# A change to a kernel

A Trainium2 kernel in raw Bass. Each change is traced through the code before it is run; then its result is given, and at the end why.

## The inputs

From the reference program:

~~~python
kernel_name = 'mk_conv_attn_hybrid_d2_conv_nchw128_r2_8d187c'
~~~

The reference program's inputs, by name, type and shape:

~~~text
x: float32 [4, 64, 32, 32]
L0_conv_gamma: float32 [64]
L0_conv_beta: float32 [64]
L0_conv_W_in: float32 [256, 64]
L0_conv_conv_w: float32 [128, 1, 4]
L0_conv_conv_b: float32 [128]
L0_conv_W_x: float32 [36, 128]
L0_conv_W_dt: float32 [128, 4]
L0_conv_b_dt: float32 [128]
L0_conv_A_log: float32 [128, 16]
L0_conv_D_skip: float32 [128]
L0_conv_W_out: float32 [64, 128]
L0_conv_W_p: float32 [64, 64]
L0_conv_b_p: float32 [64]
L0_conv_s1: float32 [1]
L0_conv_s2: float32 [1]
L1_attn_Wq: float32 [64, 64]
L1_attn_Wk: float32 [64, 64]
L1_attn_Wv: float32 [64, 64]
L1_ffn_ffn_w1: float32 [33, 19, 64, 256]
L1_ffn_ffn_b1: float32 [33, 19, 256]
L1_ffn_ffn_w2: float32 [33, 19, 256, 64]
L1_ffn_ffn_b2: float32 [33, 19, 64]
L1_ffn_wq: float32 [33, 19, 64, 64]
L1_ffn_wk: float32 [33, 19, 64, 64]
L1_ffn_wv: float32 [33, 19, 64, 64]
L1_ffn_wo: float32 [33, 19, 64, 64]
L1_ffn_attn_mask: bool [33, 19]
L1_ffn_ffn_mask: bool [33, 19]
~~~

## The kernel

This version passes the check below. Parts that the changes do not touch are left out, as marked.

~~~python
import concourse.bass as bass
from concourse import mybir
from contextlib import ExitStack
FP32 = mybir.dt.float32
BF16 = mybir.dt.bfloat16
I32 = mybir.dt.int32
U32 = mybir.dt.uint32
U8 = mybir.dt.uint8
ALU = mybir.AluOpType
ACT = mybir.ActivationFunctionType
AX = mybir.AxisListType
B, C, L = 4, 64, 1024
DI, NS, DR = 128, 16, 4
NSEQ = 2 * B
NSTEP, NOPS, HID = 33, 19, 256
XW = L + 4
HALF = 512
T2C = 2 * L
VW = 66
EPS = 1e-5
SCALE = float(C) ** -0.5
IDN, PAIR, CEN, MEAN, CAUS, SELV, IOTA, PERM = 0, 128, 256, 384, 512, 640, 672, 744
# ... lines 23 to 38 left out
        def sem(name):
            return ctx.enter_context(nc.semaphore(tag + name))
# ... lines 41 to 58 left out
        for sem, count in counts:
            eng.sem_inc(sem, count)
    def prime_pe(self, pe):
        for sem, count in ((self.q_full, 4), (self.k_full, 4), (self.v_full, 4), (self.s_full, 2 * self.GRP),
                           (self.turned, 4 * self.GRP), (self.o_full, self.GRP)):
            pe.sem_inc(sem, count)
    def prime_act(self, act):
        for sem, count in ((self.q_out, 4), (self.v_act, 2), (self.p_done, 2 * self.GRP), (self.pts_act, 2 * self.GRP), (self.rb_out, self.GRP)):
            act.sem_inc(sem, count)
    def prime_dve(self, dve):
        for sem, count in ((self.k_out, 4), (self.v_dve, 2), (self.nm_done, 2 * self.GRP), (self.pts_dve, 2 * self.GRP),
                           (self.rc_done, self.GRP), (self.o_out, self.GRP)):
# ... lines 71 to 154 left out
    def pe_turn(self, pe, k, g, r):
        nc = self.nc
        pe.wait_ge(self.p_done, 2 * (self.GRP * k + g) + r + 1)
        if g == 0 and r == 0 and not self.causal:
            pe.wait_ge(self.q_out, 4 * k + 4)
            pe.wait_ge(self.k_out, 4 * k + 4)
        for h, (a, m) in enumerate(self.halves(g)):
            if r == 0 and not (self.small(g) and self.small(g - 1)):
                atleast(pe, self.pts_act, self.evacs_done(k, g))
            if r == 0 and self.small(g - 1):
                atleast(pe, self.pts_dve, self.evacs_done(k, g))
            if r == 1 and self.small(g):
                atleast(pe, self.pts_act, self.evacs_done(k, g))
            if r == 1 and not self.small(g):
                pe.wait_ge(self.pts_dve, self.evacs_done(k, g) + len(self.halves(g)))
            o = self.turn_start(g, r)
            for j in range(a, a + m, 128):
                last = nc.tensor.transpose(self.pt[:, o + j:o + j + 128], self.p[g % 2][r][:, j:j + 128],
                                           self.w["cst"][:, IDN:IDN + 128])
            last.then_inc(self.turned, 1)
    def pe_values(self, pe, k, g, early=None):
        nc, p, bank = self.nc, g // 8, (self.ob, self.rb)[g % 2]
# ... lines 177 to 271 left out
        bank = (self.ob, self.rb)[g % 2]
# ... lines 273 to 298 left out
def build_all(nc, w, inp, scr, out):
    ctx = ExitStack()
    with ctx:
        def sb(name, shape, dt=FP32):
# ... lines 303 to 305 left out
        def sem(name):
            return ctx.enter_context(nc.semaphore(name))
        POOLED = (1, 4, 6, 8, 10, 12, 14)
        NP = len(POOLED)
        NHH, NHC, NCC, NDA, NDB, LAG = 4, 3, 4, 3, 2, 3
        LAST, UNITS, SKIP_AT, AHEAD = NSEQ - 1, NS * NSEQ, 8, 1
        u2_all = sb("u2_all", [DI, 2 * L])
        u2 = [u2_all[:, i * L:(i + 1) * L] for i in range(2)]
# ... lines 314 to 318 left out
        dtu = [dtu_all[:, i * L:(i + 1) * L] for i in range(2)]
        yg = [sb(f"yg_{i}", [DI, L]) for i in range(2)]
        bc3 = [sb(f"bc3_{i}", [128, L], BF16) for i in range(2)]
        bcf = sb("bcf", [32, L])
        da = [sb(f"da_{i}", [DI, L]) for i in range(NDA)]
        hh_all = sb("hh_all", [DI, NHH * L])
        hh = [hh_all[:, i * L:(i + 1) * L] for i in range(NHH)]
        hc = [sb(f"hc_{i}", [DI, L]) for i in range(NHC)]
        cc = [sb(f"cc_{i}", [DI, L]) for i in range(NCC)]
        bb = [sb(f"bb_{i}", [DI, L]) for i in range(2 if NP else 0)]
        dbu = [sb(f"dbu_{i}", [DI, L]) for i in range(NDB if NP else 0)]
        ex, rl = sb("ex", [DI, L]), sb("rl", [DI, L])
        pb = [ps(f"pb_{i}", [DI, L]) for i in range(2)]
        px = [ps(f"px_{h}", [128, HALF]) for h in range(2)]
        py = ps("py", [DI, L])
# ... lines 334 to 336 left out
        px_full = [sem(f"px_full{h}") for h in range(2)]
        px_free = [sem(f"px_free{h}") for h in range(2)]
        u_done, hi_done, mid_done, lo_done, bcf_done = (
            sem("u_done"), sem("hi_done"), sem("mid_done"), sem("lo_done"), sem("bcf_done"))
        g_done, d_read, e_done, one_done, lost_done, ln_done, dt_done, dtu_done = (
            sem("g_done"), sem("d_read"), sem("e_done"), sem("one_done"), sem("lost_done"),
            sem("ln_done"), sem("dt_done"), sem("dtu_done"))
        scr_in = sem("scr_in")
        c_in = [sem(f"c_in{i}") for i in range(NCC)]
        bb_in = [sem(f"bb_in{i}") for i in range(2)]
        ident, xs = w["cst"][:, IDN:IDN + 128], w["xs"]
        def half(h):
            return slice(h * HALF, (h + 1) * HALF)
# ... lines 350 to 359 left out
        X, GATE, BC, BHI, BMID, DT, ADD = range(1, 8)
        def full(s, piece):
            if s == 0:
                return {X: 1, DT: 2, ADD: 3}[piece]
# ... lines 364 to 374 stand in the diff
            return full(2 * b + 3, ADD) + 1 if b < B - 1 else full_gate(LAST) + 1
        def freed(s):
            return 1 + 2 * (s - 1) + outs_before(s - 1) if s else 0
        def freed_out(b):
            return freed(2 * b + 3) + 2 if b < B - 1 else freed(NSEQ)
        cst = w["cst"]
        nat = gate[1][:, :].rearrange("p (s c) -> p s c", c=128)
        NCA, NCB, NBC, NO, NP_, NQ, NK, NV = range(8)
        nat2 = da[1][:, 0:512].rearrange("p (s c) -> p s c", c=128)
        win, win_gates = yg[0][:, 0:2 * C].rearrange("p (j c) -> p j c", j=2), yg[0][:, C:3 * C]
        nat_x, nat_dt, conv_w, a_log = da[1][0:DR, 512:640], yg[0][:, 256:260], yg[0][:, 260:264], yg[0][:, 264:280]
        vecs, svec = yg[0][0:6, 384:512], yg[0][0:2, 512:640]
        wdtT = yg[0][0:DR, 640:768]
        wpg, wpT = yg[0][:, 768:896], yg[0][:, 896:1024]
        sval = sb("sval", [2, 1])
        mixed_done, wp_out = sem("mixed_done"), sem("wp_out")
# ... lines 391 to 402 stand in the diff
        x_in = [sem(f"x_in{p}") for p in range(2)]
        scaled, turned, turn_out, s_spread, vec_used = sem("scaled"), sem("turned"), sem("turn_out"), sem("s_spread"), sem("vec_used")
        a_exp, stats_done, aggr_done, pair_done, gn_chain = (
            sem("a_exp"), sem("stats_done"), sem("aggr_done"), sem("pair_done"), sem("gn_chain"))
        gsd_done, grs_done, z0_done, dev_done, sq_done, var_done = (
            sem("gsd_done"), sem("grs_done"), sem("z0_done"), sem("dev_done"), sem("sq_done"), sem("var_done"))
# ... lines 409 to 415 stand in the diff
        xst, vv_at = w["xst"], (B + 2) * XW
# ... lines 417 to 436 left out
        def bank(t, h):
            return t[:, h * HALF:(h + 1) * HALF]
# ... lines 439 to 486 left out
        def run(eng, state, attend, feed, select=None):
# ... lines 488 to 521 left out
                    step()
# ... lines 523 to 528 stand in the diff
            if s == 0:
                pe.wait_ge(lo_set, h + 1)
                pe.wait_ge(hi_set, h + 1)
# ... lines 532 to 537 stand in the diff
        def pe_bc(pe, s, h):
            pe.wait_ge(u_done, 2 * s + h + 1)
# ... lines 540 to 552 stand in the diff
        def pe_bc_less_mid(pe, s, h):
            pe.wait_ge(mid_done, 2 * s + h + 1)
            nc.tensor.matmul(bc_at(s, h), w["less"][:, 1, :], bc3[s % 2][:, half(h)], start=False, stop=True,
                             skip_group_check=True).then_inc(px_full[h] if s else bc0_full[h], 1)
        def pe_dt(pe, s, h):
# ... lines 558 to 563 stand in the diff
            pe.wait_ge(ln_done, 2 * s + h + 1)
# ... lines 565 to 571 stand in the diff
                pe.wait_ge(px_free[h], freed(NSEQ))
# ... lines 573 to 575 left out
                last = nc.tensor.matmul(px[h][part(t), :], w["wg"][rows, q % 2, rows], xs[rows, at:at + HALF], start=True, stop=True)
# ... lines 577 to 587 left out
        def pe_sum(pe, u):
            if u < 0:
                return
            q, n = divmod(u, NS)
            pe.wait_ge(hc_done, u + 1)
# ... lines 593 to 603 stand in the diff
                                     start=False, stop=False, skip_group_check=True)
# ... lines 605 to 614 left out
        def pe_out_late(pe, b):
            to = part(b % 2)
            for r in range(2):
                pe.wait_ge(y_free, 2 * (2 * b + 1) + r + 1)
                for s in range(2):
                    for t in range(2):
                        last = nc.tensor.matmul(px[t][to, :], w["wo"][part(t), part(r)], yg[s][part(t), half(r)],
                                                start=False, stop=(r == 1 and s == 1), skip_group_check=True)
                        if r == 1 and s == 1:
# ... lines 624 to 640 stand in the diff
            if n == 2:
                pe.wait_ge(vec_in, 16 * 6)
            if n == 3:
                pe.wait_ge(act_w_in, 16 * 8)
            if n == WDT + 1:
                pe.wait_ge(mixed_done, 7)
            atleast(pe, turn_out, n - 1)
            if n == WDT:
                pe.wait_ge(turn_out, 4)
                nc.tensor.matmul(turn_at(n), nat_x, wdtT, start=True, stop=True).then_inc(turned, 1)
                return
            src, rows, to, _ = turns[n]
            if n == len(turns) - 1:
                pe.wait_ge(s_spread, 2)
# ... lines 655 to 680 stand in the diff
                if c < 2:
                    pe.wait_ge(g_done, 2 * LAST + c + 1)
# ... lines 683 to 693 left out
            nc.tensor.matmul(mid[c], w["wp"][:, :], w["xm2"][:, col(c)], start=True, stop=True).then_inc(map_full, 1)
# ... lines 695 to 701 left out
            nc.tensor.matmul(qk[c][0], w["wq1"][:, :], zq[:, col(c)], start=True, stop=True).then_inc(at.q_full, 1)
            nc.tensor.matmul(qk[c][1], w["wk1"][:, :], zq[:, col(c)], start=True, stop=True).then_inc(at.k_full, 1)
# ... lines 704 to 707 left out
                last = nc.tensor.matmul(v_at[m][:, j * 128:(j + 1) * 128], zq[:, g * 128:(g + 1) * 128], w["wv1"][:, :],
                                        start=True, stop=True)
# ... lines 710 to 809 left out
# ... lines 810 to 849 stand in the diff
                pe_b(pe, u + 1)
                pe_sum(pe, u - LAG)
                for h in range(2):
# ... lines 853 to 867 left out
                    if q % 2 == 0 and q > 0:
                        if n == 13 and h == 0:
                            pe_out_early(pe, q // 2 - 1)
                        if n == 14 and h == 0:
# ... lines 872 to 877 stand in the diff
            pe_first_pair(pe, NS)
# ... lines 879 to 949 left out
        def act_x(act, s, h):
            act.wait_ge(px_full[h], full(s, X))
            if s >= 2:
                act.wait_ge(hc_used, 2 * (NS * (s - 2) + SKIP_AT) + 2)
# ... lines 954 to 965 stand in the diff
        def act_lo(act, s, h):
            act.wait_ge(px_full[h], full(s, BMID))
# ... lines 968 to 970 left out
        def act_dt(act, s, h):
            act.wait_ge(px_full[h], full(s, DT))
            nc.scalar.activation(ex[:, half(h)], px[h][:, :], ACT.Abs, bias=w["bdt"][:, :])
            nc.scalar.activation(rl[:, half(h)], px[h][:, :], ACT.Relu, bias=w["bdt"][:, :]).then_inc(d_read, 1)
        def act_one(act, s, h):
            act.wait_ge(d_read, 2 * s + h + 1)
            nc.scalar.activation(ex[:, half(h)], ex[:, half(h)], ACT.Exp, scale=-1.0).then_inc(e_done, 1)
            act.wait_ge(e_done, 2 * s + h + 1)
            nc.scalar.activation(px[h][:, :], ex[:, half(h)], ACT.Identity, bias=w["mone"][:, :], scale=-1.0).then_inc(one_done, 1)
# ... lines 980 to 991 stand in the diff
            atleast(act, y_free, 2 * (q - 2) + h + 1)
            nc.scalar.activation(gate[q % 2][:, half(h)], px[h][:, :], ACT.Silu).then_inc(g_done, 1)
        def act_exp(act, u):
# ... lines 995 to 1004 left out
            else:
# ... lines 1006 to 1009 left out
                to = da[k % NDA]
# ... lines 1011 to 1016 stand in the diff
            act.sem_inc(px_free[h], 1)
# ... lines 1018 to 1078 left out
        def act_feed(act, k, ka, e, n, b):
            for c in range(NCH):
                for r in range(2):
                    act.wait_ge(z1_full, 4 * (NCH * k + c) + r + 1)
                    if r == 0:
                        act.wait_ge(z2_full, NCH * k + c - 1)
# ... lines 1085 to 1090 stand in the diff
            act.dma_start(nat_x, inp["W_x"][0:DR, :]).then_inc(act_w_in, 16)
            act.dma_start(nat_dt, inp["W_dt"]).then_inc(act_w_in, 16)
# ... lines 1093 to 1099 left out
            def square(p, h):
                act.wait_ge(dev_done, 2 * p + h + 1)
# ... lines 1102 to 1108 stand in the diff
            def group(p):
                act.wait_ge(gn_chain, 3 * p + 3)
                nc.scalar.activation(gdev[:, p:p + 1], gdev[:, p:p + 1], ACT.Ln, bias=w["eps"][:, :]).then_inc(gsd_done, 1)
                act.wait_ge(gsd_done, p + 1)
                nc.scalar.activation(grs[:, p:p + 1], gdev[:, p:p + 1], ACT.Exp, scale=-0.5).then_inc(grs_done, 1)
            def raised(h):
                act.wait_ge(zn_done, h + 1)
                if h == 0:
                    act.wait_ge(turn_out, 3)
                    act.wait_ge(pad_set, 1)
                nc.scalar.activation(xs[C:128, 4 + h * HALF:4 + (h + 1) * HALF], zn[0][0:C, half(h)], ACT.Identity,
                                     bias=w["bet"][0:C, :], scale=w["gam"][0:C, :]).then_inc(hi_set, 1)
# ... lines 1121 to 1149 stand in the diff
                q, n = divmod(u, NS)
# ... lines 1151 to 1154 left out
                for h in range(2):
                    if q < LAST:
# ... lines 1157 to 1169 left out
                        if n == 11 + h:
                            act_dt_out(act, q + 1, h)
                    if n == 2:
# ... lines 1173 to 1178 stand in the diff
                act_q(act, c)
# ... lines 1180 to 1237 left out
        def dve_lost(dve, s, h):
            dve.wait_ge(one_done, 2 * s + h + 1)
            nc.vector.scalar_tensor_tensor(ex[:, half(h)], px[h][:, :], 1.0, ex[:, half(h)],
                                           ALU.add, ALU.add).then_inc(lost_done, 1)
        def dve_dtu(dve, s, h):
# ... lines 1243 to 1258 stand in the diff
            else:
# ... lines 1260 to 1265 left out
            atleast(dve, hc_done, u - NHH + 1)
# ... lines 1267 to 1272 stand in the diff
                    for t in range(2):
                        dve.wait_ge(px_full[t], full_out(q // 2 - 1))
                nc.vector.tensor_tensor(yg[q % 2][:, half(h)], py[:, half(h)], gate[q % 2][:, half(h)], ALU.mult).then_inc(y_free, 1)
        def dve_turned(dve, n):
# ... lines 1277 to 1286 stand in the diff
            here = slice(p, p + 1)
            dve.wait_ge(pair_done, p + 1)
            nc.vector.tensor_tensor(gdev[:, here], mv[:, p, 0:1], pg[p][:, 0:1], ALU.subtract).then_inc(gn_chain, 1)
            nc.vector.tensor_copy(gm[:, here], pg[p][:, 0:1]).then_inc(gn_chain, 1)
            dve.wait_ge(gn_chain, 3 * p + 1)
            nc.vector.scalar_tensor_tensor(gdev[:, here], gdev[:, here], gdev[:, here], pg[p][:, 1:2], ALU.mult, ALU.add).then_inc(gn_chain, 1)
        def dve_normed(dve, p, h):
            dve.wait_ge(grs_done, p + 1)
            dve.wait_ge(gn_chain, 3 * p + 3)
            at = p * L + h * HALF
            nc.vector.tensor_scalar(z0[p][:, half(h)], w["xst"][:, at:at + HALF], gm[:, p:p + 1], grs[:, p:p + 1],
# ... lines 1298 to 1303 stand in the diff
            if h == 0:
                dve.wait_ge(turn_out, 3)
                dve.wait_ge(pad_set, 1)
            nc.vector.tensor_scalar(xs[0:C, 3 + h * HALF:3 + (h + 1) * HALF], zn[0][0:C, half(h)], w["gam"][0:C, :], w["bet"][0:C, :],
                                    ALU.mult, ALU.add).then_inc(lo_set, 1)
# ... lines 1309 to 1320 stand in the diff
            nc.vector.tensor_tensor(mid[c], mid[c], sd_at(c), ALU.mult).then_inc(za_done, 1)
            dve.wait_ge(za_done, c + 1)
            nc.vector.scalar_tensor_tensor(t1[:, col(c)], mid[c], w["bp"][:, :], xst[:, col(c)], ALU.add, ALU.add).then_inc(t1_done, 1)
# ... lines 1324 to 1420 left out
        @block.vector
# ... lines 1422 to 1428 stand in the diff
            dve.wait_ge(win_in, 16 * 3)
            for slot, lo, hi in ((NCA, 3, 2), (NCB, 1, 0)):
# ... lines 1431 to 1469 stand in the diff
                    dve_y(dve, q - 1)
# ... lines 1471 to 1480 stand in the diff
                dve_k(dve, c)
# ... lines 1482 to 1577 left out
        @block.gpsimd
# ... lines 1579 to 1584 stand in the diff
                pool.dma_start(sval[i:i + 1, :], inp[name].rearrange("(a c) -> a c", a=1)).then_inc(s_in, 16)
# ... lines 1586 to 1607 left out
            nc.gpsimd.tensor_scalar(w["less"][:, 0, :], cst[:, IDN:IDN + 128], -1.0, None, ALU.mult).then_inc(sel_done, 1)
# ... lines 1609 to 1622 stand in the diff
                for i, at in ((0, IDN + C * k), (1, PERM)):
                    for r in range(2):
                        nc.gpsimd.tensor_scalar(w["skip"][rows, i, C * r:C * r + C], cst[rows, at:at + C],
# ... lines 1626 to 1633 stand in the diff
                pool_drive(pool, u + 2)
# ... lines 1635 to 1686 left out
        def sp_b(sp, u):
# ... lines 1688 to 1692 left out
            atleast(sp, pooled_done, k - 1)
# ... lines 1694 to 1702 stand in the diff
            for i, name in ((0, "conv_b"), (1, "b_dt"), (2, "D_skip")):
                sp.dma_start(vecs[i:i + 1, :], inp[name].rearrange("(a d) -> a d", a=1)).then_inc(vec_in, 16)
            for i, name in ((3, "gamma"), (4, "beta"), (5, "b_p")):
# ... lines 1706 to 1728 stand in the diff
# ... lines 1729 to 1760 left out
        for name, shape in scan_only.items():
# ... lines 1762 to 1789 left out
    arrays, inp = {}, {}
# ... lines 1791 to 1802 left out
~~~

## The check

Each version is built for the chip and then run in the instruction-level simulator with its race detector on. The run must end, and the outputs must be finite and agree with the reference within bounds. A version can fail by a data race, a semaphore race, a deadlock, NaN or inf, wrong values, a read of memory that it has not written, or a refusal by the build. The simulator fills memory that was never written with NaN and refuses most reads of bytes that still belong to an earlier tile.

## Change 1, to the kernel above

~~~diff
--- before.py
+++ after.py
@@ -364,11 +364,6 @@
             return 3 + 7 * (s - 1) + outs_before(s - 1) + piece
         def bc_at(s, h):
             return px[h][:, :] if s else pb[1][:, h * HALF:(h + 1) * HALF]
-        def wait_bc(eng, s, h, piece):
-            if s:
-                eng.wait_ge(px_full[h], full(s, piece))
-            else:
-                eng.wait_ge(bc0_full[h], piece - GATE)
         def full_gate(q):
             return full(q + 1, GATE if q < LAST else X)
         def full_out(b):
@@ -391,12 +386,12 @@
         a_in, bc0_full = sem("a_in"), [sem(f"bc0_full{h}") for h in range(2)]
         stats, mv = sb("stats", [128, 2, 2, 6]), sb("mv", [128, 2, 2])
         gm, gdev, grs = sb("gm", [128, 2]), sb("gdev", [128, 2]), sb("grs", [128, 2])
-        z0, zn = [dbu[p] for p in range(2)], [hh[p] for p in range(2)]
-        sq, sd = [dt[1], u2[1]], [dtu[1], yg[1]]
-        aff = [[hc[0], hc[1]], [dt[1], dtu[1]]]
-        dev_at = [[t[:, h * HALF:(h + 1) * HALF] for h in range(2)] for t in (pb[0], py)]
-        var_at = [[px[h][:, :] for h in range(2)], [pb[0][:, h * HALF:(h + 1) * HALF] for h in range(2)]]
-        pg = [dev_at[p][0][:, 0:2] for p in range(2)]
+        z0, zn = [dbu[0], yg[1]], [hh[0], yg[1]]
+        sq, sd = [dt[1], yg[0]], [dtu[1], yg[0]]
+        aff = [[hc[0], hc[1]], [w["xm2"][:, 0:L], w["xm2"][:, L:T2C]]]
+        var_at = [px[h][:, :] for h in range(2)]
+        dev_at = [[pb[0][:, h * HALF:(h + 1) * HALF] for h in range(2)], var_at]
+        pg = [dev_at[0][p][:, 0:2] for p in range(2)]
         ones_set, pad_set, nat_set = sem("ones_set"), sem("pad_set"), sem("nat_set")
         cst_in, win_in, vec_in, act_w_in, late_in, s_in = (
             sem("cst_in"), sem("win_in"), sem("vec_in"), sem("act_w_in"), sem("late_in"), sem("s_in"))
@@ -409,7 +404,8 @@
         sd_done, rs_done, zn_done, lo_set, hi_set, aff_done = (
             sem("sd_done"), sem("rs_done"), sem("zn_done"), sem("lo_set"), sem("hi_set"), sem("aff_done"))
         xs_in = [sem(f"xs_in{s}") for s in range(NSEQ)]
-        late_turned, late_out, wpg_done, wp_full = sem("late_turned"), sem("late_out"), sem("wpg_done"), sem("wp_full")
+        late_turned, late_out, wp_full = sem("late_turned"), sem("late_out"), sem("wp_full")
+        idle = da[2][:, 0:256].bitcast(BF16)
         sel_done, small_done, skip_set = sem("sel_done"), sem("small_done"), sem("skip_set")
         def xs_at(s):
             return ((s % 2) * B + s // 2) * XW
@@ -523,6 +519,7 @@
             with eng.If(eng.snap(word_regs[0]) < NSTEP):
                 more()
             return n_steps
+        xd = inp["x"].rearrange("(p r) c h w -> p (r c) (h w)", r=2)
         block = ctx.enter_context(nc.Block())
         def pe_x(pe, s, h):
             atleast(pe, px_free[h], freed(s))
@@ -532,6 +529,10 @@
                 pe.wait_ge(rs_done, h + 1)
             elif h == 0:
                 pe.wait_ge(xs_in[s], 32)
+                if s == 1:
+                    pe.wait_ge(turn_out, WDT + 5)
+            if s == 2:
+                pe.wait_ge(zn_done, 2 + h + 1)
             at = xs_at(s) + h * HALF
             nc.tensor.matmul(px[h][:, :], w["wca"][:, s % 2, :], xs[:, at + 3:at + 3 + HALF], start=True, stop=False)
             nc.tensor.matmul(px[h][:, :], w["wcb"][:, s % 2, :], xs[:, at + 1:at + 1 + HALF], start=False, stop=True).then_inc(px_full[h], 1)
@@ -540,13 +541,13 @@
             if s:
                 pe.wait_ge(g_done, 2 * (s - 1) + h + 1)
             else:
-                pe.wait_ge(turn_out, len(turns))
+                pe.wait_ge(turn_out, WDT)
             nc.tensor.matmul(bc_at(s, h), w["wbc"][:, :], u2[s % 2][:, half(h)], start=True, stop=False,
                              skip_group_check=True).then_inc(px_full[h] if s else bc0_full[h], 1)
         def pe_bc_less_hi(pe, s, h):
             pe.wait_ge(hi_done, 2 * s + h + 1)
             if s == 0:
-                pe.wait_ge(sel_done, 4)
+                pe.wait_ge(sel_done, 3)
             pe.wait_ge(bcf_done, 2 * s + h + 1)
             nc.tensor.matmul(bc_at(s, h), w["less"][:, 0, :], bc3[s % 2][:, half(h)], start=False, stop=False,
                              skip_group_check=True).then_inc(px_full[h] if s else bc0_full[h], 1)
@@ -558,6 +559,8 @@
             pe.wait_ge(u_done, 2 * s + h + 1)
             if s:
                 pe.wait_ge(px_free[h], freed(s) + 1)
+            else:
+                pe.wait_ge(turn_out, WDT + 1)
             nc.tensor.matmul(px[h][:, :], w["wdt"][:, :], u2[s % 2][:, half(h)], start=True, stop=False,
                              skip_group_check=True).then_inc(px_full[h], 1)
         def pe_dt_add(pe, s, h):
@@ -565,7 +568,17 @@
             nc.tensor.matmul(px[h][:, :], ident, ex[:, half(h)], start=False, stop=False, skip_group_check=True)
             nc.tensor.matmul(px[h][:, :], ident, rl[:, half(h)], start=False, stop=True,
                              skip_group_check=True).then_inc(px_full[h], 1)
+        def pe_sum0(pe, h):
+            if h == 0:
+                pe.wait_ge(turn_out, len(turns))
+            pe.wait_ge(d_read, h + 1)
+            nc.tensor.matmul(bank(py, h), ident, rl[:, half(h)], start=True, stop=False, skip_group_check=True)
+        def pe_sum0_lost(pe, h):
+            pe.wait_ge(lost_done, h + 1)
+            nc.tensor.matmul(bank(py, h), ident, ex[:, half(h)], start=False, stop=True, skip_group_check=True).then_inc(px_full[h], 1)
         def pe_gate(pe, q, h):
+            if q == 0:
+                pe.wait_ge(late_out, 1)
             if q < LAST:
                 pe.wait_ge(u_done, 2 * (q + 1) + h + 1)
             else:
@@ -593,11 +606,15 @@
             for r in range(2):
                 if n == 0:
                     atleast(pe, y_free, 2 * (q - 1) + r + 1)
+                if u == 0:
+                    pe.wait_ge(wp_out, 3)
                 for t in range(2):
                     last = nc.tensor.matmul(py[part(t), half(r)], ident[part(r), part(r)], hc[u % NHC][part(r), half(t)],
                                             start=(n == 0), stop=(n == NS - 1), skip_group_check=True)
                 last.then_inc(hc_used, 1)
         def pe_skip(pe, q):
+            if q == 0:
+                pe.wait_ge(sel_done, 5)
             for r in range(2):
                 for t in range(2):
                     nc.tensor.matmul(py[part(t), half(r)], w["dskd"][part(r), part(r)], u2[q % 2][part(r), half(t)],
@@ -624,17 +641,17 @@
                             last.then_inc(px_full[t], 1)
         early = [(nat[:, NCA, :], 128, w["wca"][:, 0, :], 1.0), (nat[:, NCB, :], 128, w["wcb"][:, 0, :], 1.0),
                  (vecs[:, :], 6, w["vcol"][:, 0, :], 1.0), (nat_dt, 128, wdtT, 1.0), (nat[:, NBC, :], 128, w["wbc"][:, :], 1.0)]
-        later = [(win_gates, 128, w["wg"][:, 0, :], 1.0), (nat[:, NO, :], 128, w["wo"][:, :], 1.0),
-                 (svec, 2, w["scol"][:, :], 1.0)]
-        mixed = [(nat2[:, 0, :], 128, w["wca"][:, 1, :], 1.0), (nat2[:, 1, :], 128, w["wcb"][:, 1, :], 1.0),
-                 (nat2[:, 2, :], 128, w["wg"][:, 1, :], 1.0), (nat2[0:6, 3, :], 6, w["vcol"][:, 1, :], 1.0)]
-        late = [(nat[:, NP_, :], wpT), (nat[:, NQ, :], w["wq1"][:, :]), (nat[:, NK, :], w["wk1"][:, :]), (nat[:, NV, :], w["wv1"][:, :])]
+        mixed = [(nat2[0:6, 3, :], 6, w["vcol"][:, 1, :], 1.0),
+                 (nat2[:, 0, :], 128, w["wca"][:, 1, :], 1.0), (nat2[:, 1, :], 128, w["wcb"][:, 1, :], 1.0),
+                 (nat2[:, 2, :], 128, w["wg"][:, 1, :], 1.0)]
+        later = [(svec, 2, w["scol"][:, :], 1.0)]
+        late = [(win_gates, w["wg"][:, 0, :]), (nat[:, NO, :], w["wo"][:, :]), (nat[:, NP_, :], wpT), (nat[:, NQ, :], w["wq1"][:, :]), (nat[:, NK, :], w["wk1"][:, :]), (nat[:, NV, :], w["wv1"][:, :])]
         WDT = len(early)
         turns = early + [None] + mixed + later
         def turn_at(n, shape=(128, 128)):
-            return pb[1][0:shape[0], (n % 2) * HALF:(n % 2) * HALF + shape[1]]
+            return py[0:shape[0], (n % 2) * HALF:(n % 2) * HALF + shape[1]]
         def late_at(n):
-            return pb[0][:, (n % 2) * HALF:(n % 2) * HALF + 128]
+            return py[:, (n % 2) * HALF:(n % 2) * HALF + 128]
         def pe_turn(pe, n):
             if n == 0:
                 pe.wait_ge(scaled, 4)
@@ -655,26 +672,34 @@
             nc.tensor.transpose(turn_at(n, to.shape), src, cst[0:rows, IDN:IDN + rows]).then_inc(turned, 1)
         def pe_pair(pe, p):
             pe.wait_ge(aggr_done, p + 1)
+            if p == 1:
+                pe.wait_ge(zn_done, 2)
             nc.tensor.matmul(pg[p], cst[:, PAIR:PAIR + 128], mv[:, p, :], start=True, stop=True).then_inc(pair_done, 1)
         def pe_dev(pe, p, h):
             pe.wait_ge(z0_done, 2 * p + h + 1)
+            if p == 1:
+                pe.wait_ge(px_free[h], freed(2))
             nc.tensor.matmul(dev_at[p][h], cst[:, CEN:CEN + 128], z0[p][:, half(h)], start=True, stop=True).then_inc(dev_done, 1)
         def pe_var(pe, p, h):
             pe.wait_ge(sq_done, 2 * p + h + 1)
-            if p == 1:
-                pe.wait_ge(wp_out, 2)
-            nc.tensor.matmul(var_at[p][h], cst[:, MEAN:MEAN + 128], sq[p][:, half(h)], start=True, stop=True).then_inc(var_done, 1)
+            nc.tensor.matmul(var_at[h], cst[:, MEAN:MEAN + 128], sq[p][:, half(h)], start=True, stop=True).then_inc(var_done, 1)
+        def pe_again(pe, h):
+            pe.wait_ge(sd_done, 2 + h + 1)
+            nc.tensor.matmul(dev_at[1][h], cst[:, CEN:CEN + 128], z0[1][:, half(h)], start=True, stop=True).then_inc(dev_done, 1)
+        def pe_warm(pe, times):
+            for _ in range(times):
+                nc.tensor.matmul(pb[1][:, 0:HALF], idle[:, 0:128], idle, start=True, stop=True)
         def pe_late(pe):
             pe.wait_ge(late_in, 16 * 8)
-            pe.wait_ge(zn_done, 2)
+            pe.wait_ge(dt_done, 2)
             for n, (src, to) in enumerate(late):
                 atleast(pe, late_out, n - 1)
                 nc.tensor.transpose(late_at(n), src, cst[:, IDN:IDN + 128]).then_inc(late_turned, 1)
         def pe_wp(pe):
-            pe.wait_ge(wpg_done, 1)
+            pe.wait_ge(wp_out, 1)
             pe.wait_ge(late_out, len(late))
             nc.tensor.matmul(late_at(0), cst[:, CEN:CEN + 128], wpg, start=True, stop=True)
-            nc.tensor.matmul(pb[0][:, 128:129], wpT, w["bet"][:, :], start=True, stop=True).then_inc(wp_full, 1)
+            nc.tensor.matmul(py[:, 128:129], wpT, w["bet"][:, :], start=True, stop=True).then_inc(wp_full, 1)
         def pe_mid_dev(pe, call, c):
             if call == IN:
                 pe.wait_ge(xm_done, 2 * B * (c // 2 + 1) // 2)
@@ -810,40 +835,38 @@
         def _(pe):
             ea.prime_pe(pe)
             ea.prime(pe, (wo_full, NCH), (z1_full, 4 * NCH), (z2_full, NCH))
+            pe.wait_ge(ones_set, 3)
+            pe_warm(pe, 18)
             pe.wait_ge(cst_in, 16)
             pe_pair(pe, 0)
+            pe_warm(pe, 7)
             for h in range(2):
                 pe_dev(pe, 0, h)
             for n in range(2):
                 pe_turn(pe, n)
-            pe_pair(pe, 1)
             for h in range(2):
                 pe_var(pe, 0, h)
             for n in range(2, WDT + 1):
                 pe_turn(pe, n)
-            for h in range(2):
-                pe_dev(pe, 1, h)
-            for n in range(WDT + 1, WDT + 5):
+            pe_warm(pe, 7)
+            pe_x(pe, 0, 0)
+            for n in range(WDT + 1, WDT + 3):
+                pe_turn(pe, n)
+            pe_x(pe, 0, 1)
+            for n in range(WDT + 3, len(turns)):
                 pe_turn(pe, n)
             for h in range(2):
-                pe_x(pe, 0, h)
-            for n in range(WDT + 5, len(turns)):
-                pe_turn(pe, n)
+                pe_bc(pe, 0, h)
+                pe_dt(pe, 0, h)
+            pe_pair(pe, 1)
             for h in range(2):
-                pe_dt(pe, 0, h)
-            for h in range(2):
-                pe_bc(pe, 0, h)
-            pe_late(pe)
-            pe_wp(pe)
-            for h in range(2):
-                pe_var(pe, 1, h)
-            for h in range(2):
+                pe_sum0(pe, h)
                 pe_bc_less_hi(pe, 0, h)
-            for h in range(2):
-                pe_dt_add(pe, 0, h)
+            pe_sum0_lost(pe, 0)
             for h in range(2):
                 pe_bc_less_mid(pe, 0, h)
-            pe.wait_ge(sel_done, 5)
+            pe_sum0_lost(pe, 1)
+            pe.wait_ge(sel_done, 4)
             pe_b(pe, 0)
             for u in range(UNITS):
                 q, n = divmod(u, NS)
@@ -872,6 +895,17 @@
                             pe_out_late(pe, q // 2 - 1)
                     if n == 5 and h == 0:
                         pe_skip(pe, q)
+                if u == 0:
+                    pe_late(pe)
+                    pe_wp(pe)
+                if q == 0:
+                    for h in range(2):
+                        if n == 13:
+                            pe_dev(pe, 1, h)
+                        if n == 14:
+                            pe_var(pe, 1, h)
+                        if n == 15:
+                            pe_again(pe, h)
                 if q == LAST:
                     pe_first_pair(pe, n)
             pe_qk(pe, 0)
@@ -954,12 +988,11 @@
                 act.wait_ge(dtu_done, 2 * (s - 2) + h + 1)
             nc.scalar.activation(u2[s % 2][:, half(h)], px[h][:, :], ACT.Silu, bias=w["cb"][:, :]).then_inc(u_done, 1)
         def act_hi(act, s, h):
-            wait_bc(act, s, h, BC)
+            act.wait_ge(px_full[h], full(s, BC))
             atleast(act, b_full, own_count(NS * (s - 1)))
-            nc.scalar.activation(bc3[s % 2][:, half(h)], bc_at(s, h), ACT.Copy).then_inc(hi_done, 1)
-            if s:
-                act.wait_ge(scr_in, 16 * s)
-                nc.scalar.activation(bcf[:, half(h)], px[h][0:32, :], ACT.Copy).then_inc(bcf_done, 1)
+            nc.scalar.activation(bc3[s % 2][:, half(h)], px[h][:, :], ACT.Copy).then_inc(hi_done, 1)
+            act.wait_ge(scr_in, 16 * s)
+            nc.scalar.activation(bcf[:, half(h)], px[h][0:32, :], ACT.Copy).then_inc(bcf_done, 1)
         def act_mid(act, s, h):
             act.wait_ge(px_full[h], full(s, BHI))
             nc.scalar.activation(bc3[s % 2][64:128, half(h)], px[h][64:128, :], ACT.Copy).then_inc(mid_done, 1)
@@ -980,12 +1013,26 @@
         def act_ln(act, s, h):
             act.wait_ge(lost_done, 2 * s + h + 1)
             nc.scalar.activation(px[h][:, :], px[h][:, :], ACT.Ln, scale=-1.0).then_inc(ln_done, 1)
+        def act_ln0(act, h):
+            act.wait_ge(lost_done, h + 1)
+            nc.scalar.activation(dt[0][:, half(h)], px[h][:, :], ACT.Ln, scale=-1.0).then_inc(ln_done, 1)
+        def act_late(act, n):
+            act.wait_ge(late_turned, n + 1)
+            nc.scalar.activation(late[n][1], late_at(n), ACT.Copy).then_inc(late_out, 1)
+            if late[n][1] is wpT:
+                act.wait_ge(late_out, n + 1)
+                nc.scalar.activation(wpg, wpT, ACT.Identity, scale=w["gam"][:, :]).then_inc(wp_out, 1)
+        def act_wp(act):
+            act.wait_ge(wp_full, 1)
+            nc.scalar.activation(w["wp"][:, :], late_at(0), ACT.Copy).then_inc(wp_out, 1)
+            nc.scalar.activation(w["bp"][:, :], py[:, 128:129], ACT.Identity, bias=w["vcol"][:, 0, 5:6]).then_inc(wp_out, 1)
+        def act_affine(act, kind):
+            act.wait_ge(zn_done, 4)
+            nc.scalar.activation(aff[1][kind], zn[1][:, :], ACT.Identity, bias=w["vcol"][:, kind, 4:5],
+                                 scale=w["vcol"][:, kind, 3:4]).then_inc(aff_done, 1)
         def act_dt_out(act, s, h):
             act.wait_ge(px_full[h], full(s, ADD))
             atleast(act, scan_done, NS * (s - 1))
-            if s == 1:
-                for v in (4, 6):
-                    act.wait_ge(xs_in[v], 32)
             nc.scalar.activation(dt[s % 2][:, half(h)], px[h][:, :], ACT.Copy).then_inc(dt_done, 1)
         def act_gate(act, q, h):
             act.wait_ge(px_full[h], full_gate(q))
@@ -1011,6 +1058,9 @@
             nc.scalar.activation(to[:, :], dt[q % 2][:, :], ACT.Exp, scale=w["aneg"][:, n:n + 1]).then_inc(da_done, 1)
         def act_out(act, b, h):
             act.wait_ge(px_full[h], full_out(b))
+            if b == 0:
+                for s in range(4, NSEQ):
+                    act.wait_ge(xs_in[s], 32)
             r, at = C * (b % 2), (b // 2) * L + h * HALF
             nc.scalar.activation(w["xm2"][r:r + C, at:at + HALF], px[h][r:r + C, :], ACT.Copy).then_inc(xm_done, 1)
             act.wait_ge(xm_done, 2 * b + h + 1)
@@ -1085,6 +1135,7 @@
                     nc.scalar.activation(zh[c % 2][r][0], bank(pb[r], 0), ACT.Relu, bias=b1[:, 0:1]).then_inc(zh_act, 1)
         @block.scalar
         def _(act):
+            act.dma_start(w["xst"][:, HALF:L], xd[0, :, HALF:L]).then_inc(x_in[0], 16)
             act.dma_start(cst[:, :], inp["consts"]).then_inc(cst_in, 16)
             for row in (0, 64, 96, 32):
                 act.dma_start(nat[row:row + 32, NBC, :], inp["W_x"][DR:DR + 32, :]).then_inc(act_w_in, 16)
@@ -1102,7 +1153,7 @@
                 nc.scalar.activation(sq[p][:, half(h)], dev_at[p][h], ACT.Square).then_inc(sq_done, 1)
             def log(p, h):
                 act.wait_ge(var_done, 2 * p + h + 1)
-                nc.scalar.activation(sd[p][:, half(h)], var_at[p][h], ACT.Ln, bias=w["eps"][:, :]).then_inc(sd_done, 1)
+                nc.scalar.activation(sd[p][:, half(h)], var_at[h], ACT.Ln, bias=w["eps"][:, :]).then_inc(sd_done, 1)
             def inverse(p, h):
                 act.wait_ge(sd_done, 2 * p + h + 1)
                 nc.scalar.activation(sd[p][:, half(h)], sd[p][:, half(h)], ACT.Exp, scale=-0.5).then_inc(rs_done, 1)
@@ -1121,29 +1172,24 @@
             group(0)
             for h in range(2):
                 square(0, h)
-            group(1)
+            act.wait_ge(a_in, 16)
+            nc.scalar.activation(w["aneg"][:, :], a_log, ACT.Exp).then_inc(a_exp, 1)
             for h in range(2):
                 log(0, h)
                 inverse(0, h)
-            for h in range(2):
-                raised(h)
-            for h in range(2):
-                square(1, h)
-            act.wait_ge(a_in, 16)
-            nc.scalar.activation(w["aneg"][:, :], a_log, ACT.Exp).then_inc(a_exp, 1)
+            raised(0)
+            act.preload_act_table_set("silu_and_others")
+            raised(1)
             for h in range(2):
                 act_x(act, 0, h)
-            act.preload_act_table_set("exp_and_others")
-            for piece in (act_dt, act_one, act_hi, act_ln):
-                for h in range(2):
-                    piece(act, 0, h)
-            for h in range(2):
-                log(1, h)
-            act.preload_act_table_set("exp_and_others")
-            for h in range(2):
-                inverse(1, h)
-            for h in range(2):
-                act_dt_out(act, 0, h)
+            act.preload_act_table_set("natural_log_exp_and_others")
+            act_dt(act, 0, 0)
+            act_one(act, 0, 0)
+            act_dt(act, 0, 1)
+            act_ln0(act, 0)
+            act_one(act, 0, 1)
+            act_ln0(act, 1)
+            act.wait_ge(dt_done, 2)
             act.wait_ge(small_done, 1)
             act_exp(act, 0)
             for u in range(UNITS):
@@ -1173,6 +1219,24 @@
                         act_gate(act, q, h)
                     if q % 2 == 0 and q > 0 and n == 15:
                         act_out(act, q // 2 - 1, h)
+                if n == 2 and q < LAST:
+                    act.preload_act_table_set("natural_log_exp_and_others")
+                if u == 0:
+                    group(1)
+                    for i in range(len(late)):
+                        act_late(act, i)
+                    act_wp(act)
+                if u == 14:
+                    for h in range(2):
+                        square(1, h)
+                if u == 15:
+                    for h in range(2):
+                        log(1, h)
+                    for h in range(2):
+                        inverse(1, h)
+                if u == NS + 3:
+                    for kind in range(2):
+                        act_affine(act, kind)
                 if q == LAST:
                     act_first_pair(act, n)
             for c in range(2):
@@ -1243,16 +1307,19 @@
             dve.wait_ge(dt_done, 2 * s + h + 1)
             if s >= 2:
                 dve.wait_ge(pooled_done, NP * (s - 1))
-            if s == 1:
-                for v in (5, 7):
-                    dve.wait_ge(xs_in[v], 32)
-            nc.vector.tensor_tensor(dtu[s % 2][:, half(h)], px[h][:, :], u2[s % 2][:, half(h)], ALU.mult).then_inc(dtu_done, 1)
+            nc.vector.tensor_tensor(dtu[s % 2][:, half(h)], px[h][:, :] if s else dt[0][:, half(h)], u2[s % 2][:, half(h)], ALU.mult).then_inc(dtu_done, 1)
             dve.wait_ge(dtu_done, 2 * s + h + 1)
             dve.sem_inc(px_free[h], 1)
+        def dve_dt0(dve, h):
+            dve.wait_ge(px_full[h], full(0, ADD))
+            dve.wait_ge(ln_done, h + 1)
+            nc.vector.tensor_tensor(dt[0][:, half(h)], bank(py, h), dt[0][:, half(h)], ALU.add).then_inc(dt_done, 1)
         def dve_unit(dve, u):
             q, n = divmod(u, NS)
             if n == 0:
                 dve.wait_ge(dtu_done, 2 * q + 2)
+            if u == 0:
+                dve.wait_ge(aff_done, 2)
             if pooled(u):
                 dve.wait_ge(pooled_done, pool_count(u) + 1)
                 decay, drive = pb[u % 2], dbu[pool_count(u) % NDB]
@@ -1267,6 +1334,8 @@
             nc.vector.tensor_tensor_scan(hh[u % NHH][:, :], decay[:, :], drive[:, :], 0.0,
                                          ALU.mult, ALU.add).then_inc(scan_done, 1)
         def dve_y(dve, q):
+            if q == 1:
+                dve.wait_ge(aff_done, 4)
             for h in range(2):
                 dve.wait_ge(hc_used, 2 * NS * (q + 1) - 1 + h)
                 if q >= 2 and h == 0:
@@ -1277,10 +1346,11 @@
             to, by = (w["wdt"][:, :], 1.0) if n == WDT else turns[n][2:]
             dve.wait_ge(turned, n + 1)
             nc.vector.tensor_scalar(to, turn_at(n, to.shape), by, None, ALU.mult).then_inc(turn_out, 1)
-        def dve_stats(dve, p):
-            dve.wait_ge(x_in[p], 16)
-            for h in range(2):
-                nc.vector.bn_stats(stats[:, p, h, :], w["xst"][:, p * L + h * HALF:p * L + (h + 1) * HALF]).then_inc(stats_done, 1)
+        def dve_stats(dve, p, h):
+            if h == 0 or p == 0:
+                dve.wait_ge(x_in[p], 16 if p else 32)
+            nc.vector.bn_stats(stats[:, p, h, :], w["xst"][:, p * L + h * HALF:p * L + (h + 1) * HALF]).then_inc(stats_done, 1)
+        def dve_aggr(dve, p):
             dve.wait_ge(stats_done, 2 * p + 2)
             nc.vector.bn_aggr(mv[:, p, :], stats[:, p, :, :].rearrange("p h s -> p (h s)")).then_inc(aggr_done, 1)
         def dve_group(dve, p):
@@ -1298,6 +1368,8 @@
                                     ALU.subtract, ALU.mult).then_inc(z0_done, 1)
         def dve_zn(dve, p, h):
             dve.wait_ge(rs_done, 2 * p + h + 1)
+            if p == 1:
+                dve.wait_ge(dev_done, 4 + h + 1)
             nc.vector.tensor_tensor(zn[p][:, half(h)], dev_at[p][h], sd[p][:, half(h)], ALU.mult).then_inc(zn_done, 1)
         def dve_lowered(dve, h):
             dve.wait_ge(zn_done, h + 1)
@@ -1309,12 +1381,6 @@
         def dve_copied(dve, to, src, ready, done):
             dve.wait_ge(*ready)
             nc.vector.tensor_copy(to, src).then_inc(done, 1)
-        def dve_late(dve, n):
-            dve.wait_ge(late_turned, n + 1)
-            nc.vector.tensor_copy(late[n][1], late_at(n)).then_inc(late_out, 1)
-            if n == 0:
-                dve.wait_ge(late_out, 1)
-                nc.vector.tensor_scalar(wpg, wpT, w["gam"][:, :], None, ALU.mult).then_inc(wpg_done, 1)
         def dve_t1(dve, c):
             dve.wait_ge(ln_rs, nth(IN, c) + 1)
             dve.wait_ge(map_full, c + 1)
@@ -1422,7 +1488,9 @@
         def _(dve):
             ea.prime_dve(dve)
             ea.prime(dve, (h_ffn, NCH), (zh_dve, 2 * NCH))
-            dve_stats(dve, 0)
+            for h in range(2):
+                dve_stats(dve, 0, h)
+            dve_aggr(dve, 0)
             dve_group(dve, 0)
             for h in range(2):
                 dve_normed(dve, 0, h)
@@ -1431,39 +1499,36 @@
                 for part, tap in ((0, lo), (1, hi)):
                     nc.vector.tensor_scalar(nat[:, slot, C * part:C * part + C], win[:, 0, :],
                                             conv_w[:, tap:tap + 1], None, ALU.mult).then_inc(scaled, 1)
-            dve_stats(dve, 1)
             for n in range(2):
                 dve_turned(dve, n)
-            dve_group(dve, 1)
-            for n in range(2, WDT + 1):
+            dve_stats(dve, 1, 0)
+            for n in range(2, 4):
                 dve_turned(dve, n)
-            for h in range(2):
-                dve_normed(dve, 1, h)
             for h in range(2):
                 dve_zn(dve, 0, h)
                 dve_lowered(dve, h)
-            for n in range(WDT + 1, WDT + 5):
+            for n in range(4, WDT + 3):
                 dve_turned(dve, n)
-            for n in range(WDT + 5, len(turns)):
+            dve_stats(dve, 1, 1)
+            dve_aggr(dve, 1)
+            for n in range(WDT + 3, len(turns)):
                 dve_turned(dve, n)
-            for n in range(len(late)):
-                dve_late(dve, n)
-            dve.wait_ge(wp_full, 1)
-            nc.vector.tensor_copy(w["wp"][:, :], late_at(0)).then_inc(wp_out, 1)
-            nc.vector.tensor_tensor(w["bp"][:, :], w["vcol"][:, 0, 5:6], pb[0][:, 128:129], ALU.add).then_inc(wp_out, 1)
             dve.wait_ge(a_exp, 1)
             nc.vector.tensor_scalar(w["aneg"][:, :], w["aneg"][:, :], -1.0, None, ALU.mult).then_inc(small_done, 1)
             for h in range(2):
-                dve_lost(dve, 0, h)
-            for h in range(2):
-                dve_copied(dve, bcf[:, half(h)], bc_at(0, h)[0:32, :], (hi_done, h + 1), bcf_done)
-            for h in range(2):
-                dve_copied(dve, bc3[0][64:128, half(h)], bc_at(0, h)[64:128, :], (bc0_full[h], 2), mid_done)
-            for h in range(2):
-                dve_zn(dve, 1, h)
-                dve_copied(dve, bc3[0][96:128, half(h)], bc_at(0, h)[96:128, :], (bc0_full[h], 3), lo_done)
-            for h in range(2):
-                dve_dtu(dve, 0, h)
+                dve_copied(dve, bc3[0][:, half(h)], bc_at(0, h), (bc0_full[h], 1), hi_done)
+                dve_copied(dve, bcf[:, half(h)], bc_at(0, h)[0:32, :], (bc0_full[h], 1), bcf_done)
+            dve_group(dve, 1)
+            dve_copied(dve, bc3[0][64:128, half(0)], bc_at(0, 0)[64:128, :], (bc0_full[0], 2), mid_done)
+            dve_lost(dve, 0, 0)
+            dve_copied(dve, bc3[0][64:128, half(1)], bc_at(0, 1)[64:128, :], (bc0_full[1], 2), mid_done)
+            dve_copied(dve, bc3[0][96:128, half(0)], bc_at(0, 0)[96:128, :], (bc0_full[0], 3), lo_done)
+            dve_dt0(dve, 0)
+            dve_dtu(dve, 0, 0)
+            dve_lost(dve, 0, 1)
+            dve_copied(dve, bc3[0][96:128, half(1)], bc_at(0, 1)[96:128, :], (bc0_full[1], 3), lo_done)
+            dve_dt0(dve, 1)
+            dve_dtu(dve, 0, 1)
             for u in range(UNITS):
                 q, n = divmod(u, NS)
                 if n == LAG and q > 0:
@@ -1471,10 +1536,14 @@
                 dve_unit(dve, u)
                 for h in range(2):
                     if q < LAST:
+                        if u == 4:
+                            dve_normed(dve, 1, h)
                         if n == 9 + h:
                             dve_lost(dve, q + 1, h)
                         if n == 11 + h:
                             dve_dtu(dve, q + 1, h)
+                    if u == NS - 1:
+                        dve_zn(dve, 1, h)
                 if q == LAST:
                     dve_first_pair(dve, n)
             for c in range(2):
@@ -1579,6 +1648,7 @@
         def _(pool):
             nc.gpsimd.memset(w["eps"][:, :], EPS).then_inc(ones_set, 1)
             nc.gpsimd.memset(w["mone"][:, :], -1.0).then_inc(ones_set, 1)
+            nc.gpsimd.memset(idle, 0.0).then_inc(ones_set, 1)
             nc.gpsimd.memset(nat[:, NP_:NV + 1, :], 0.0).then_inc(nat_set, 1)
             pool.wait_ge(nat_set, 1)
             for i, name in ((0, "s1"), (1, "s2")):
@@ -1609,14 +1679,11 @@
             nc.gpsimd.tensor_scalar(w["less"][:, 1, 0:96], cst[:, IDN:IDN + 96], 0.0, None, ALU.mult).then_inc(sel_done, 1)
             nc.gpsimd.tensor_scalar(w["less"][:, 1, 96:128], cst[:, IDN + 96:IDN + 128], -1.0, None, ALU.mult).then_inc(sel_done, 1)
             nc.gpsimd.tensor_copy(w["sel"][:, :, :], cst[:, SELV:SELV + NS].unsqueeze(2).broadcast_to((128, NS, 128))).then_inc(sel_done, 1)
-            def affine(p, kind):
-                if kind and p == 0:
-                    pool.wait_ge(turn_out, WDT + 5)
-                pool.wait_ge(zn_done, 2 * p + 2)
-                nc.gpsimd.tensor_scalar(aff[p][kind][:, :], zn[p][:, :], w["vcol"][:, kind, 3:4], w["vcol"][:, kind, 4:5],
+            for kind in range(2):
+                pool.wait_ge(zn_done, 2)
+                pool.wait_ge(turn_out, WDT + 2 if kind else 3)
+                nc.gpsimd.tensor_scalar(aff[0][kind][:, :], zn[0][:, :], w["vcol"][:, kind, 3:4], w["vcol"][:, kind, 4:5],
                                         ALU.mult, ALU.add).then_inc(aff_done, 1)
-            affine(0, 1)
-            affine(0, 0)
             pool.wait_ge(turn_out, len(turns))
             for k in range(2):
                 rows = slice(C * k, C * k + C)
@@ -1626,8 +1693,6 @@
                                                 w["scol"][rows, i:i + 1], None, ALU.mult).then_inc(skip_set, 1)
                 pool.wait_ge(skip_set, 4 * k + 4)
             nc.gpsimd.tensor_scalar(w["dskd"][:, :], cst[:, IDN:IDN + 128], w["dsk"][:, :], None, ALU.mult).then_inc(sel_done, 1)
-            affine(1, 0)
-            affine(1, 1)
             for u in range(2):
                 pool_drive(pool, u)
             for u in range(UNITS):
@@ -1694,9 +1759,7 @@
             sp.dma_start(bb[k % 2][:, :], scr[q % 2, n:n + 1, :].broadcast_to((128, L))).then_inc(bb_in[k % 2], 16)
         @block.sync
         def _(sp):
-            xd = inp["x"].rearrange("(p r) c h w -> p (r c) (h w)", r=2)
-            for p in range(2):
-                sp.dma_start(w["xst"][:, p * L:(p + 1) * L], xd[p, :, :]).then_inc(x_in[p], 16)
+            sp.dma_start(w["xst"][:, 0:HALF], xd[0, :, 0:HALF]).then_inc(x_in[0], 16)
             sp.dma_start(win, inp["W_in"].rearrange("(j d) c -> d j c", j=2)).then_inc(win_in, 16)
             sp.dma_start(yg[0][:, 2 * C:3 * C], inp["W_in"][DI:2 * DI, :]).then_inc(win_in, 16)
             sp.dma_start(conv_w, inp["conv_w"].rearrange("d a k -> d (a k)")).then_inc(win_in, 16)
@@ -1706,23 +1769,23 @@
                 sp.dma_start(vecs[i:i + 1, :].rearrange("a (r c) -> a r c", r=2),
                              inp[name].rearrange("(a r c) -> a r c", a=1, r=1).broadcast_to((1, 2, C))).then_inc(vec_in, 16)
             sp.dma_start(a_log, inp["A_log"]).then_inc(a_in, 16)
+            sp.dma_start(w["xst"][:, L:T2C], xd[1, :, :]).then_inc(x_in[1], 16)
             def spread(s):
                 b, kind = s // 2, s % 2
                 p, rows = b // 2, slice(C * (b % 2), C * (b % 2) + C)
-                sp.wait_ge(aff_done, 2 * p + (1 if kind != p else 2))
+                sp.wait_ge(aff_done, 2 * p + kind + 1)
                 sp.wait_ge(pad_set, 1)
                 sp.dma_start(xs[0:C, xs_at(s) + 3:xs_at(s) + 3 + L], aff[p][kind][rows, :]).then_inc(xs_in[s], 16)
                 sp.dma_start(xs[C:128, xs_at(s) + 4:xs_at(s) + 4 + L], aff[p][kind][rows, :]).then_inc(xs_in[s], 16)
-            for s in (1, 3, 2):
+            for s in (2, 1, 3):
                 spread(s)
             sp_scratch(sp, 0)
             for u in range(3):
                 sp_b(sp, u)
             for u in range(UNITS):
                 q, n = divmod(u, NS)
-                if u == 4:
-                    for s in range(4, NSEQ):
-                        spread(s)
+                if NS + 8 <= u < NS + 12:
+                    spread(u - NS - 4)
                 sp_c(sp, u)
                 sp_b(sp, u + 3)
                 if n == 8 and q < LAST:
~~~

### Trace

1. Diff in order.
- `wait_bc` goes. The second-pair norm buffers move: `z0[1]`, `zn[1]` to `yg[1]`; `sq[1]`, `sd[1]` to `yg[0]`; `aff[1]` to `xm2`; `dev_at[1]` and `var_at` to `px`; `pg[1]` to `pb[0]` bank 1.
- `idle` is added in `da[2]`, and `xd` is hoisted.
- `pe_x`, `pe_bc`, `pe_dt`, `pe_gate`, `pe_sum` and `pe_skip` get new waits. `pe_sum0`, `pe_sum0_lost`, `pe_again` and `pe_warm` are new.
- Turns are reordered and moved to `py`; `late` has 6 entries in `py`.
- PE prologue is reordered; second-pair norm runs at u=13, 14, 15.
- ACT: `act_ln0`, `act_late`, `act_wp`, `act_affine`; `act_out(0)` waits for `xs_in[4..7]`.
- DVE: `dve_dt0`, split stats, scan hooks at u=4 and u=15, and a wait in `dve_y(1)`.
- Pool: the `idle` memset and only `aff[0]`. SP: split x loads, spreads 4..7 at u=24..27.

2. Loads. `x_in[0]` gets 16 from the sync queue and 16 from the scalar queue on disjoint columns. `dve_stats(0, h)` waits for 32, the full total, so no partial count passes. `x_in[1]` has one DMA and a wait for 16. `stats_done` reaches 4 before `dve_aggr(1)`.

3. Turn indices. WDT=5 and `len(turns)`=5+1+4+1=11: 6 is vcol1, 7 wca1, 8 wcb1, 9 wg1, 10 scol. Pool kind 0 waits for 3 (vcol0 is index 2) and kind 1 for 7 (index 6). `pe_x(1)` waits for 10 and needs 9. `pe_bc(0)` waits for 5 (wbc is index 4), `pe_dt(0)` for 6. Every count covers its weight.

4. Can the prologue turns deadlock? DVE does turned 0..3, then `dve_zn(0, h)`. PE issues turn 4 at `turn_out` 3 and turn 5 at 4, so neither needs DVE's turned 4; `pe_var(0)` is issued earlier, so `rs_done` comes. PE then takes `pe_x(0,0)` on `lo_set`, `hi_set` and `rs_done` 1, all fed. Turn 6 needs `turn_out` 5, DVE's next step. It progresses.

5. Warm matmuls write `pb[1]` bank 0 from `idle`: 256 fp32 columns seen as 512 bf16, memset by Pool and awaited by `pe.wait_ge(ones_set, 3)`. The last warm precedes `pe_bc(0)`, whose `start=True` overwrites. `da[2]` is rewritten by a later exp, which follows `act.wait_ge(dt_done, 2)`, itself behind PE work after the warms.

6. `pg[1]` sits in `pb[0]` columns 512..513. `pe_pair(1)` waits for `zn_done` 2, which covers DVE's reads of the old dev and, through sq, var and rs, ACT's squares. `pe_b(0)` rewrites `pb[0]`: has DVE finished `dve_group(1)`? `pe_sum0_lost(0)` waits for `lost_done` 1, and `dve_lost(0,0)` stands after `dve_group(1)` on that FIFO engine. Ordered.

7. First softplus. px is -(1+e); `act_ln0` writes ln into `dt[0]`, PE puts rl + ex into `py`, and `dve_dt0` adds them: the same terms as before. `px_full[h]` goes 1 (X), 2 (DT), 3 (`pe_sum0_lost`), matching `full(0, ADD)`=3. `dve_dt0` has one PSUM operand. `pe_sum0` waits for `turn_out` 11, so both `py` banks are evacuated. `px_free[h]` rises after dtu, behind `ln_done`, so ACT has read px.

8. Interlock there. DVE order is hi and bcf for both halves, group, mid0, lost0, mid1, lo0, dt0(0), dtu, lost1, lo1, dt0(1). PE order is sum0(0), less_hi(0), sum0(1), less_hi(1), sum0_lost(0), less_mid(0), less_mid(1), sum0_lost(1). mid0 needs less_hi(0); lost0 needs `one_done` 1; lo0 needs less_mid(0), which needs mid0. `act_one(0,1)` follows `act_ln0(0)`, which needs only `lost_done` 1. No cycle. Each rewrite of `bc3` rows waits for the matmul that read them (`bc0_full` 2, then 3).

9. `act_exp(1)` writes `pb[1]`, which held bc. ACT waits for `dt_done` 2, and `dve_dt0(1)` is issued after the lo1 copy, so the reads are over.

10. Late weights. `pe_late` waits for `dt_done` 2 before reusing `py`. `late_at` alternates banks under `late_out` n-1. `pe_wp` waits for `wp_out` 1 and `late_out` 6. The bp matmul's `start=True` in the same bank clears bits, not data, as the Trainium skill's PSUM page states, and wp's sum is already complete. `pe_sum(0)` waits for `wp_out` 3 before writing `py`. `pe_gate(0)` waits for `late_out` 1; its call is in omitted lines. ACT takes the gate at n=2, consistent with a PE call after the u=0 tail, but the line is not visible.

11. Pair 1. `dve_normed(1)` at u=4 needs `grs_done` 2 from ACT at u=0. At u=13 `pe_dev` waits for `px_free[h]` ≥ `freed(2)` = 3 plus outs, zero for q=0; dtu(1) at DVE u=11 and 12 supplies it. At u=14 ACT squares into `yg[0]` (`dev_done` 3, 4); earlier tenants wpT, wpg and win_gates were last read before `wp_full`, which `act_wp` awaited. `pe_var` overwrites px after `sq_done` 3, 4. At u=15 log reads it, `pe_again` waits for `sd_done` 3, 4, and `dve_zn` waits for `rs_done` and `dev_done` 5, 6. `zn[1]` overwrites `z0[1]` only after `dev_done` shows the matmul read it. `pe_x(2, h)` waits for `zn_done` 3, 4.

12. Can u=14 or u=15 hang? PE u=14 has issued b(15) and sum(11) before blocking on ACT's u=14 tail. The visible dependencies of ACT's exps and DVE's units reach back, not to PE u=15. DVE blocks at u=15 only after `dve_unit(15)`.

13. `aff[1]`. ACT at u=19 waits for `zn_done` 4, then `aff_done` becomes 3 and 4. Pool's 1 and 2 came first, because `dve_unit(0)` waits for `aff_done` 2 and zn_done 4 is a later DVE result, so the mixed incrementers are ordered. Spreads 4..7 wait for 3 or 4. `act_out(0)` waits for `xs_in[4..7]` ≥ 32 before writing `xm2`. `dve_y(1)` waits for `aff_done` 4 before touching `yg[1]`. `dve_y(0)` at u=19 writes `yg[0]` after DVE's own read at u=15. `xm2`'s dtype is declared in omitted lines.

14. Removed waits. xs_in 4..7 on `act_dt_out` and `dve_dtu` protected `dt[1]` and `dtu[1]`, no longer `aff[1]`. `sel_done` 5 before `pe_b(0)` is replaced: less needs 3, sel 4, dskd 5 in `pe_skip(0)`; the `hh[0]` hazard is covered by `dve_unit(0)`'s `aff_done` 2.

15. Weighing. No fault follows from the printed lines. The riskiest new access is the triple reuse of `px` for dev, var and dev again, closed by `pe.wait_ge(px_free[h], freed(2))`, `sd_done` and the `zn_done` wait in `pe_x(2)`. Residual risk is the hidden position of `pe_gate(0)` and the dtype of `xm2`. The forecast is a pass.

Verdict before the run: it passes the check (chance of passing: 78 in 100).

### Result

The version passed the check. It also gave the right result on a Trainium2 chip.

## Why change 1 passed

A near version failed with a data race:

~~~text
PsumBankConflict: PSUM bank conflict (core 0): DVE READ(px_0) and the earlier Activation READ(px_0) both use PSUM bank 4, partitions 0-31, and nothing orders them: the earlier instruction is Activation instruction #28 and engine DVE is only synchronized with Activation instructions through #27.
Prior Instruction I-4981 : ACT Activation wait:S[one_done]>=1 out=[dt.float32@dt_all_set:[[2048, 128], [1, 512]]] in=[dt.float32@px_0_set:[[512, 128], [1, 512]], 0, -1, 0] func=ActivationFunctionType.Ln  update:S[ln_done]++1
[cut]
~~~

From that version to this one:

~~~diff
--- before.py
+++ after.py
@@ -1015,5 +1015,5 @@
             nc.scalar.activation(px[h][:, :], px[h][:, :], ACT.Ln, scale=-1.0).then_inc(ln_done, 1)
         def act_ln0(act, h):
-            act.wait_ge(one_done, h + 1)
+            act.wait_ge(lost_done, h + 1)
             nc.scalar.activation(dt[0][:, half(h)], px[h][:, :], ACT.Ln, scale=-1.0).then_inc(ln_done, 1)
         def act_late(act, n):
@@ -1184,8 +1184,10 @@
                 act_x(act, 0, h)
             act.preload_act_table_set("natural_log_exp_and_others")
-            for h in range(2):
-                act_dt(act, 0, h)
-                act_one(act, 0, h)
-                act_ln0(act, h)
+            act_dt(act, 0, 0)
+            act_one(act, 0, 0)
+            act_dt(act, 0, 1)
+            act_ln0(act, 0)
+            act_one(act, 0, 1)
+            act_ln0(act, 1)
             act.wait_ge(dt_done, 2)
             act.wait_ge(small_done, 1)
@@ -1317,4 +1319,6 @@
             if n == 0:
                 dve.wait_ge(dtu_done, 2 * q + 2)
+            if u == 0:
+                dve.wait_ge(aff_done, 2)
             if pooled(u):
                 dve.wait_ge(pooled_done, pool_count(u) + 1)
~~~

The easiest place to break is the first softplus. After `act_one` writes `px[h]`, two engines read that PSUM bank: `dve_lost` through `scalar_tensor_tensor` and `act_ln0` through `ACT.Ln`.

In the near version both waited only for `one_done`, so nothing ordered them. The message names DVE READ(px_0) against an Activation READ(px_0) whose wait is `S[one_done]>=1`, in bank 4, partitions 0-31. That is half 0.

`act.wait_ge(lost_done, h + 1)` now starts the Ln only after the DVE read has completed. The old `act_ln` has the same wait, because it overwrites px. `act_ln0` writes `dt[0]`, so no data dependency asks for it. The deciding rule comes from the Trainium skill's PSUM page and the message agrees: two engines must not touch one bank and quadrant together, reads against reads included.

The second hunk puts `act_dt(act, 0, 1)` ahead of `act_ln0(act, 0)`, which likely fills the time spent on that wait. That order without the new wait, or the new wait in the old order, was not run. The third hunk makes `dve_unit(0)` wait for `aff_done` 2, which orders the first scan behind Pool's read of `hh[0]`; it does not touch the bank in the message. `dve_dt0` waits for `ln_done`, and `px_free` rises only after `dve_dtu`, so PE reuse of px stays ordered.

The trace in hindsight. The forecast was right. Steps 7 and 8 come nearest: step 7 orders ACT's px read before `px_free` rises, and step 8 says `act_ln0(0)` "needs only `lost_done` 1". Neither asks whether the DVE and ACT reads of px could collide, so the decisive use of that wait was passed over as a deadlock check.



Steps 10 and 13 admit left-out lines: the `pe_gate(0)` call and the dtype of `xm2`. Step 12's account of exps and units, step 6's target of `pe_b(0)` and step 9's claim that `act_exp(1)` writes `pb[1]` also lean on left-out code. The pass settles the `pe_gate(0)` and `xm2` doubts in the simulator, and the correct chip result agrees.

To carry over. When an in-place PSUM operation is redirected to write elsewhere, check that its wait on the other engine's reader of that bank remains: two reads by different engines in one bank and quadrant still need an order.
